# A change to a kernel

A Trainium2 kernel in raw Bass. Each change is traced through the code before it is run; then its result is given, and at the end why.

## The inputs

From the reference program:

~~~python
kernel_name = 'mk_perceiver_d1_seqx_r4_5a2f39'
~~~

The reference program's inputs, by name, type and shape:

~~~text
x: float32 [2, 256, 512]
ctx_2048: float32 [2, 4096, 512]
itok_BxS_0_1023: int32 [2, 256]
L0_xattn_W_kvc: float32 [512, 128]
L0_xattn_W_dq: float32 [512, 192]
L0_xattn_W_uq: float32 [192, 2048]
L0_xattn_W_qr: float32 [192, 1024]
L0_xattn_W_uk: float32 [128, 2048]
L0_xattn_W_kr: float32 [128, 64]
L0_xattn_W_uv: float32 [128, 2048]
L0_xattn_W_o: float32 [2048, 512]
L0_attn_Wq: float32 [512, 1024]
L0_attn_Wk: float32 [512, 512]
L0_attn_Wv: float32 [512, 512]
L0_attn_Wo: float32 [1024, 512]
L0_ffn_w_gate: float32 [1408, 512]
L0_ffn_w_up: float32 [1408, 512]
L0_ffn_w_down: float32 [512, 1408]
L0_ffn_up_reorder_index: int32 [512]
L0_ffn_down_reorder_index: int32 [1408]
~~~

## The kernel

This version passes the check below. Parts that the changes do not touch are left out, as marked.

~~~python
from contextlib import ExitStack
import numpy as np
import concourse.bass as bass
from concourse import mybir
F32 = mybir.dt.float32
BF16 = mybir.dt.bfloat16
I32 = mybir.dt.int32
U32 = mybir.dt.uint32
ALU = mybir.AluOpType
ACT = mybir.ActivationFunctionType
AX = mybir.AxisListType
P = 128
B, S, D = 2, 256, 512
LK = 4096
NT = B * S // P
TPB = S // P
DC = D // P
H, HD, KVC, QC, R = 16, 128, 128, 192, 64
QLO, QHI = P, QC - P
LOOKBACK = 8
WIN = LOOKBACK + 1
GQ = P // H
NG = P // GQ
GK = WIN * GQ
GN = 96
# ... lines 26 to 28 left out
NH, NKV, AD = 16, 8, 64
# ... lines 30 to 32 left out
VW = 66
FI = 1408
NB = FI // P
# ... lines 36 to 38 left out
NPC = NB + D // P
THALF = [(0, 6), (6, 5)]
ROUND = 1.5 * 2.0 ** 14
# ... lines 42 to 49 stand in the diff
class Banks:
    def __init__(self, tensors, done, read):
        self.tensors, self.done, self.read = tensors, done, read
        self.n, self.n_done, self.n_read = 0, [0] * len(tensors), [0] * len(tensors)
        self.slots = {}
    def take(self, key):
        assert key not in self.slots, key
        i = self.n % len(self.tensors)
        self.n += 1
        free = (self.read[i], self.n_read[i])
        self.n_done[i] += 1
        self.n_read[i] += 1
        s = Slot(self.tensors[i], free, (self.done[i], self.n_done[i]), (self.read[i], self.n_read[i]))
        self.slots[key] = s
        return s
class Own:
    def __init__(self, sem):
        self.sem, self.n = sem, 0
    def inc(self, ins):
        self.n += 1
        ins.then_inc(self.sem, 1)
# ... lines 71 to 81 left out
def turned(ti, point):
    def out(t, place):
        return [j // 3 - 1 for j in qsteps(t, place) if j and j % 3 == 0]
    if point == 0:
        return out(ti - 1, 9)[1:] + out(ti - 1, 10)[1:] if ti else []
    if point == 5:
        return (out(ti, 9) + out(ti, 10))[:1]
    return [p for place in {1: (0, 1), 2: (2, 3), 3: (4, 5), 4: (6, 7, 8)}[point] for p in out(ti, place)]
# ... lines 90 to 93 left out
class Arena:
    def __init__(self, nc, at):
        self.nc, self.at = nc, at
    def put(self, name, shape, dt=F32):
        size = int(np.prod(shape[1:])) * (2 if dt == BF16 else 4)
        t = self.nc.alloc_sbuf_tensor_at(name, shape, dt, offset=self.at)
        self.at += (size + 31) // 32 * 32
        return t
def build(nc, a, out):
    with ExitStack() as es:
        T, A, V, G, SP = nc.tensor, nc.scalar, nc.vector, nc.gpsimd, nc.sync
        def sem(name):
            return es.enter_context(nc.semaphore(name))
        banks = Banks([es.enter_context(nc.psum_tensor(f"ps{i}", [P, 512], F32)) for i in range(7)],
                      [sem(f"s_ps_done{i}") for i in range(7)], [sem(f"s_ps_read{i}") for i in range(7)])
        obank = Banks([es.enter_context(nc.psum_tensor("psO", [P, 512], F32))], [sem("s_po_done")], [sem("s_po_read")])
        at, ot_at = banks.slots, obank.slots
        m = Arena(nc, (nc.sbuf_base + 31) // 32 * 32)
        ident, identb = m.put("ident", [P, P]), m.put("identb", [P, P], BF16)
        x1, tab = m.put("x1", [P, NT * D]), m.put("tab", [P, NT * P])
        half, st, st_s = m.put("half", [P, 1]), m.put("st", [P, 12]), m.put("st_s", [P, 12])
        hN, hT = m.put("hN", [P, D]), m.put("hT", [P, D])
        segi = m.put("segi", [P, NT], I32)
        seg, beg, upos, bstart = (m.put(n, [P, NT]) for n in ("seg", "beg", "upos", "bstart"))
        idxc, idxr, di = m.put("idxc", [P, NT], I32), m.put("idxr", [P, NT], I32), m.put("di", [P, NB], I32)
        wsc = m.put("wsc", [P, 2 * NB + D // P])
        wst = [m.put(f"wst{i}", [P, 6]) for i in range(3)]
        tri = m.put("tri", [P, P])
# ... lines 122 to 160 stand in the diff
        xf, xm, xq, xqT = m.put("xf", [P, D]), m.put("xm", [P, D], BF16), m.put("xq", [P, D], BF16), m.put("xqT", [P, D], BF16)
        assert m.at <= at_fold
        m = Arena(nc, at_fold)
        wq = m.put("wq", [P, DC * NH * AD])
        assert m.at <= at_vo
        m = Arena(nc, at_vo)
        wao = m.put("wao", [P, 8 * D])
        wsg, wsu, wsd = m.put("wsg", [P, FI]), m.put("wsu", [P, FI]), m.put("wsd", [P, D])
# ... lines 169 to 185 left out
        v1 = [m.put(f"v{i}", [P, NKV * VW]) for i in range(NT)]
        g, t = [m.put(f"g{i}", [P, FW]) for i in range(2)] + [g2, g3], m.put("t", [P, FI])
# ... lines 188 to 190 left out
        qrows = nc.dram_tensor("q_rows", (NB, P, 2 * D), BF16).ap()
        qdown = nc.dram_tensor("q_down", (DC, P, FI), BF16).ap()
        scales = nc.dram_tensor("q_scales", (2 * NB + D // P, P), F32).ap()
# ... lines 194 to 200 stand in the diff
        s_var, s_rstd, s_hN = sem("s_var"), sem("s_rstd"), sem("s_hN")
# ... lines 202 to 208 stand in the diff
        s_xtop, s_xmag, s_xq = sem("s_xtop"), sem("s_xmag"), sem("s_xq")
        s_silu, s_gated = sem("s_silu"), sem("s_gated")
        s_ttop, s_tmag, s_tq, s_ot = sem("s_ttop"), sem("s_tmag"), sem("s_tq"), sem("s_ot")
        dve, act = Own(sem("s_dve_own")), Own(sem("s_act_own"))
        def take(key, ring=banks):
            ps = ring.take(key)
# ... lines 215 to 246 stand in the diff
            for k in range(DC):
                ins = T.transpose(ps.t[:, k * P:(k + 1) * P], hN[:, k * P:(k + 1) * P], ident[:])
            ins.then_inc(ps.done[0], 1)
        def pe_window_transposes(ti, s):
            for jj in range(3):
                ps = take(("wt", ti, 3 * s + jj))
                for k in range(DC):
                    o = (3 * s + jj) * D + k * P
                    ins = T.transpose(ps.t[:, k * P:(k + 1) * P], cg[:, o:o + P], ident[:])
                ins.then_inc(ps.done[0], 1)
        def pe_key_latents(ti, s):
            ps = take(("kl", ti, s))
            for jj in range(3):
                T.wait_ge(*at["wt", ti, 3 * s + jj].read)
            cb = ct[(3 * ti + s) % 2]
            matmuls([(ps.t[:, 0:3 * P], [(wkvc[:, k * KVC:(k + 1) * KVC], cb[:, k * 3 * P:(k + 1) * 3 * P])
# ... lines 263 to 268 stand in the diff
            for h in range(H):
                if turn and h == H // 2:
                    pe_turn(turned(ti + 1, 4))
                ins = T.matmul(po.t[:], ov[:, h, :], vo[:, h * D:(h + 1) * D], start=h == 0, stop=h == H - 1)
            ins.then_inc(po.done[0], 1)
            if turn:
                pe_turn(turned(ti + 1, 5))
        def pe_turn(pieces):
            for p in pieces:
                T.wait_ge(s_wout, p + 1)
                T.wait_ge(s_identb, 1)
                for n, (o, blocks) in enumerate(halves(p)):
                    ps = take(("wq", p, n))
                    pb = ps.t[:].bitcast(BF16)
                    for j in range(blocks):
                        ins = T.transpose(pb[:, j * P:(j + 1) * P], wm[p % 3][:, (o + j) * P:(o + j + 1) * P], identb[:])
                    ins.then_inc(ps.done[0], 1)
        def pe_cross(ti):
            T.wait_ge(ld["cg"], 16 * (ti + 1))
            pe_window_transposes(ti, 0)
            for s in range(3):
                if s < 2:
                    pe_window_transposes(ti, s + 1)
                else:
                    pe_h_transpose(("hT", ti), s_hN, ti)
                if ti == 0 and s == 0:
                    T.wait_ge(ld["wkvc"], 16)
# ... lines 296 to 301 stand in the diff
                for jj in range(3):
                    ins = T.transpose(ps.t[:, jj * P:(jj + 1) * P], rt[:, (3 * s + jj) * P:(3 * s + jj + 1) * P], ident[:])
                ins.then_inc(ps.done[0], 1)
# ... lines 305 to 328 stand in the diff
                ps = take(("kr", ti, s))
                T.wait_ge(*at["kl", ti, s].read)
                matmuls([(ps.t[:, 0:3 * P], [(wkr[:], kc[:, s * 3 * P:(s + 1) * 3 * P])])]).then_inc(ps.done[0], 1)
            pe_turn(turned(ti, 2))
            for n in range(4):
                ps = take(("qT", ti, n))
                T.wait_ge(s_qn, 2 * ti + n // 2 + 1)
                for i in range(4):
                    ins = T.transpose(ps.t[:, i * P:(i + 1) * P], qn[:, (4 * n + i) * P:(4 * n + i + 1) * P], ident[:])
                ins.then_inc(ps.done[0], 1)
            for n in range(4):
                ps = take(("kn", ti, n))
                for i in range(4):
                    g = 4 * n + i
                    ins = T.transpose(ps.t[0:GK, i * P:(i + 1) * P], kc[:, g * GK:(g + 1) * GK], ident[:])
                ins.then_inc(ps.done[0], 1)
            pe_turn(turned(ti, 3))
            for n in range(4):
                T.wait_ge(*at["qa", ti, n].read)
                T.wait_ge(*at["qT", ti, n].read)
            for s in range(3):
                T.wait_ge(*at["kr", ti, s].read)
# ... lines 351 to 357 stand in the diff
                          [(eg[:, g % (NG // MB) * P:(g % (NG // MB) + 1) * P], msk[:, g // (NG // MB) * GN:(g // (NG // MB) + 1) * GN]),
                           (qa[:, g * P:(g + 1) * P], kc[:, g * GK:g * GK + GN]),
                           (qr[:, g * P:(g + 1) * P], kr[:, g * GK:g * GK + GN])])
                         for i, g in enumerate(range(4 * n, 4 * n + 4))]).then_inc(ps.done[0], 1)
            if ti == NT - 1:
# ... lines 363 to 368 stand in the diff
            for n in range(4):
                if n < 3:
                    pe_weights_transposed(ti, n + 1)
                ps = take(("oc", ti, n))
# ... lines 373 to 376 left out
        def pe_weights_transposed(ti, n):
            ps = take(("pT", ti, n))
            T.wait_ge(s_prob, 4 * ti + n + 1)
            for i in range(4):
                ins = T.transpose(ps.t[0:GK, i * P:(i + 1) * P], pr[n][:, i * GK:(i + 1) * GK], ident[:])
            ins.then_inc(ps.done[0], 1)
        def pe_project_queries(i, n):
# ... lines 384 to 386 left out
            matmuls([(ps.t[:], [(hT[:, k * P:(k + 1) * P], wq[:, k * 1024 + n * 512:k * 1024 + (n + 1) * 512])
                                for k in range(DC)])]).then_inc(ps.done[0], 1)
        def pe_project_keys(i):
# ... lines 390 to 393 left out
            matmuls([(ps.t[:], [(hT[:, k * P:(k + 1) * P], wk[:, k * 512:(k + 1) * 512]) for k in range(DC)])]).then_inc(ps.done[0], 1)
        def pe_project_values(i):
# ... lines 396 to 398 left out
            matmuls([(ps.t[:], [(hT[:, k * P:(k + 1) * P], wv[:, k * 512:(k + 1) * 512]) for k in range(DC)])]).then_inc(ps.done[0], 1)
        def pe_project_transposes(i):
            for n in range(2):
                ps = take(("skT", i, n))
                T.wait_ge(s_sn, 3 * i + 1)
                for j in range(4):
                    ins = T.transpose(ps.t[:, j * P:(j + 1) * P], kn2[:, (4 * n + j) * P:(4 * n + j + 1) * P], ident[:])
                ins.then_inc(ps.done[0], 1)
            for n in range(2):
                ps = take(("sqT", i, n))
                T.wait_ge(s_sn, 3 * i + n + 2)
                for j in range(4):
                    ins = T.transpose(ps.t[:, j * P:(j + 1) * P], sn[:, (4 * n + j) * P:(4 * n + j + 1) * P], ident[:])
                ins.then_inc(ps.done[0], 1)
# ... lines 413 to 444 left out
        def pe_attention_transposes(i):
            for n in range(2):
                ps = take(("yT", i, n))
                T.wait_ge(*at["y", i, 3].read)
                for j in range(4):
                    ins = T.transpose(ps.t[:, j * P:(j + 1) * P], yn[:, (4 * n + j) * P:(4 * n + j + 1) * P], ident[:])
                ins.then_inc(ps.done[0], 1)
        def pe_attention_out(i):
# ... lines 453 to 457 left out
            matmuls([(ps.t[:], [(yT[:, k * P:(k + 1) * P], wao[:, k * D:(k + 1) * D]) for k in range(8)])]).then_inc(ps.done[0], 1)
        def pe_x_transposes(i):
# ... lines 460 to 462 left out
            for k in range(DC):
                ins = T.transpose(pb[:, k * P:(k + 1) * P], xq[:, k * P:(k + 1) * P], identb[:])
            ins.then_inc(ps.done[0], 1)
        def pe_ffn_in(i):
            for c in range(NCH):
                o, n = chunk(c)
                for key, qw in (("pg", qwg), ("pu", qwu)):
                    ps = take((key, i, c))
                    T.wait_ge(*at["xq", i].read)
                    if i == 0 and c == 0:
                        T.wait_ge(ld["qwg" if key == "pg" else "qwu"], 16)
                    wv_ = qw[:].rearrange("p (c k f) -> p c k f", c=NB, k=DC)
                    matmuls([(ps.t[:, 0:n], [(xqT[:, k * P:(k + 1) * P], wv_[:, o // P:(o + n) // P, k, :])
                                             for k in range(DC)])]).then_inc(ps.done[0], 1)
        def pe_t_transposes(i):
            for n, (o, blocks) in enumerate(THALF):
# ... lines 479 to 481 left out
                for j in range(blocks):
                    ins = T.transpose(pb[:, j * P:(j + 1) * P], tq[:, (o + j) * P:(o + j + 1) * P], identb[:])
                ins.then_inc(ps.done[0], 1)
        def pe_ffn_out(i):
            po = take(("pd", i), obank)
# ... lines 487 to 489 left out
                T.wait_ge(*at["tq", i, n].read)
            wv_ = qwd[:].rearrange("p (c k f) -> p c k f", c=DC, k=NB)
# ... lines 492 to 503 stand in the diff
            pe_project_queries(0, 0)
            pe_project_queries(0, 1)
            pe_project_values(0)
            pe_h_transpose(("shT", 1), s_hN_s, 1)
            pe_turn(turned(NT, 0))
            pe_output_projection(NT - 1, False)
# ... lines 510 to 574 left out
            pe_t_transposes(3)
            pe_ffn_out(3)
# ... lines 577 to 582 stand in the diff
                    cb = ct[(3 * ti + m // 3) % 2]
                    if 3 * ti + m // 3 >= 2:
# ... lines 585 to 587 left out
                    copy_out(cb[:].rearrange("p (k j q) -> p k j q", k=DC, j=3)[:, :, m % 3, :], ps,
                             ps.t[:].rearrange("p (k q) -> p k q", k=DC))
                if m == 4:
                    act_turned(turned(ti, 0))
# ... lines 592 to 597 stand in the diff
                    if ti:
                        A.wait_ge(*at["kr", ti - 1, s].read)
                    copy_out(rtT[:].rearrange("p (g j q) -> p j g q", g=NG, j=WIN)[:, 3 * s:3 * s + 3], ps,
# ... lines 601 to 620 stand in the diff
            act_turned(turned(ti, 3))
            act_quant(qtops(ti, 5))
            for n in range(4):
                A.wait_ge(*at["sc", ti, n].read)
                A.activation(pr[n][:], pr[n][:], ACT.Exp, scale=XSCALE).then_inc(s_exp, 1)
                if n:
                    act_quant(qtops(ti, 5 + n))
            if ti == NT - 1:
                A.wait_ge(*at["qc", NT - 1].done)
# ... lines 630 to 669 left out
        def act_unit(i, u):
            no = unit_no(i, u)
            x = px[no % 3]
            if no == 0:
                A.wait_ge(*ot_at["xo", NT - 1].done)
# ... lines 675 to 697 left out
        def act_silu(i):
            for c in range(NCH):
                n = chunk(c)[1]
                A.wait_ge(*at["pg", i, c].read)
                A.activation(g[c][:, 0:n], g[c][:, 0:n], ACT.Silu).then_inc(s_silu, 1)
        def act_t_magnitude(i):
# ... lines 704 to 706 left out
            for o, blocks in THALF:
                e = slice(o * P, (o + blocks) * P)
                A.activation(tm[:, e], t[:, e], ACT.Abs, scale=ts[i % 2][:, 4:5]).then_inc(s_tmag, 1)
        def act_t_transposed(i):
            if i:
                A.wait_ge(*ot_at["pd", i - 1].done)
            for n, (o, blocks) in enumerate(THALF):
# ... lines 714 to 725 stand in the diff
            act_project_values(0)
            act_turned(turned(NT, 0))
# ... lines 728 to 773 left out
        def copy_in(dst, ps, src):
            V.wait_ge(*ps.done)
            V.tensor_copy(dst, src).then_inc(ps.read[0], 1)
# ... lines 777 to 799 left out
        def dve_indices():
# ... lines 801 to 810 left out
            dve.inc(V.tensor_tensor(upos[:], seg[:], beg[:], ALU.subtract))
            V.wait_ge(ld["ident"], 16)
# ... lines 813 to 818 stand in the diff
                    xin = x1[:, ti * D:(ti + 1) * D]
                    if ti:
                        V.wait_ge(*at["hT", ti - 1].done)
                    else:
                        V.wait_ge(ld["x1"], 16)
                    dve_layer_norm(xin, st, hN, s_var, s_rstd, s_hN, ti)
                if s < 3:
                    for m in range(3 * s, 3 * s + 3):
                        if not on_act("wt", m):
# ... lines 828 to 831 left out
                            copy_in(ct[(3 * ti + s) % 2][:].rearrange("p (k j q) -> p k j q", k=DC, j=3)[:, :, m % 3, :], ps,
                                    ps.t[:].rearrange("p (k q) -> p k q", k=DC))
                if s:
                    ps = at["kl", ti, s - 1]
                    if ti:
                        V.wait_ge(*at["kn", ti - 1, 3].done)
                    copy_in(kc[:, 0:NG * GK].rearrange("p (g j q) -> p j g q", g=NG, j=WIN)[:, 3 * s - 3:3 * s], ps,
# ... lines 839 to 844 stand in the diff
            uc = upos[:, ti:ti + 1]
            V.tensor_scalar(mtmp[:, 0:GK], pat[:, GK:], uc, NEG, ALU.is_gt, ALU.mult)
            dve.inc(V.tensor_scalar(mtmp[:, GK:], pat[:, GK:], uc, -float(LOOKBACK), ALU.subtract, ALU.is_lt))
            V.wait_ge(dve.sem, dve.n)
            dve.inc(V.scalar_tensor_tensor(mtmp[:, GK:], mtmp[:, GK:], NEG, mtmp[:, 0:GK], ALU.mult, ALU.add))
            V.wait_ge(dve.sem, dve.n)
            if ti == 0:
                V.wait_ge(s_zero, 1)
            for b in range(MB):
                r = slice(b * P // MB, (b + 1) * P // MB)
                ins = V.tensor_tensor(msk[r, b * GN:b * GN + GK], mtmp[r, GK:], pat[r, 0:GK], ALU.add)
            ins.then_inc(s_msk, 1)
            for s in range(3):
                if not on_act("rt", s):
                    ps = at["rt", ti, s]
                    copy_in(rtT[:].rearrange("p (g j q) -> p j g q", g=NG, j=WIN)[:, 3 * s:3 * s + 3], ps,
                            ps.t[:, 0:3 * P].rearrange("p (j g q) -> p j g q", j=3, g=NG))
            if ti == 0:
                V.wait_ge(ld["tab"], 16)
            for n in range(2):
                if 2 * ti + n:
                    V.wait_ge(s_qn, 2 * ti + n)
                dve_rope(at["qr", ti, n], 8, tab[:, ti * P:ti * P + AD], tab[:, ti * P + AD:ti * P + 2 * AD], ra, rb, s_rot)
# ... lines 868 to 874 stand in the diff
                V.wait_ge(*at["rt", ti, s].read)
                V.wait_ge(*ps.done)
                rv = rtT[:, s * 3 * P:(s + 1) * 3 * P]
                V.tensor_tensor(kr[:, s * 3 * P:(s + 1) * 3 * P], ps.t[:, 0:3 * P], rv, ALU.mult).then_inc(ps.read[0], 1)
            for n in range(4):
                if not on_act("qT", n):
                    ps = at["qT", ti, n]
                    copy_in(by_hq(qr, 4 * n, 4), ps, ps.t[:].rearrange("p (h q) -> p h q", h=4))
# ... lines 883 to 885 left out
            for n in range(4):
                p, s, ps = pr[n], sm[n], at["sc", ti, n]
                sv = ps.t[:, 0:4 * GN].rearrange("p (g k) -> p g k", g=4)[:, :, 0:GK]
                pv = p[:].rearrange("p (g k) -> p g k", g=4)
# ... lines 890 to 894 left out
                V.tensor_tensor(pv, sv, s[:, 0:4].unsqueeze(2).to_broadcast([P, 4, GK]), ALU.subtract).then_inc(ps.read[0], 1)
                dve_quant(ti, 6 + n)
                V.wait_ge(s_exp, 4 * ti + n + 1)
                dve.inc(V.tensor_reduce(s[:, 4:8], pv, AX.X, ALU.add))
                V.wait_ge(dve.sem, dve.n)
                V.reciprocal(s[:, 8:12], s[:, 4:8]).then_inc(s_rec, 1)
# ... lines 901 to 946 left out
        def dve_self_norm(i):
            if i:
                V.wait_ge(*at["shT", i - 1].done)
            else:
                V.wait_ge(*at["hT", NT - 1].done)
# ... lines 952 to 1078 left out
            V.wait_ge(*po.read)
            V.tensor_tensor(ot[:], ot[:], xin, ALU.add).then_inc(s_ot, 1)
        def vector_program():
# ... lines 1082 to 1097 stand in the diff
            dve_self_rope(0, 1)
            dve_self_rope(0, 2)
            dve_self_norm(1)
            dve_output_projection(NT - 1)
# ... lines 1102 to 1168 left out
        def pool_rstd(st, var, rstd, no):
            G.wait_ge(var, no + 1)
            G.tensor_tensor(st[:, 9:10], st[:, 8:9], half[:], ALU.pow).then_inc(rstd, 1)
        def pool_gather(ti):
            if ti == 0:
                G.wait_ge(s_idx, 2)
            else:
                G.wait_ge(*at["wt", ti - 1, 8].done)
            G.indirect_dma_start(cg[:], None, a["ctx"].rearrange("b s d -> (b s) d"),
                                 bass.IndirectOffsetOnAxis(ap=idxc[:, ti:ti + 1], axis=0)).then_inc(ld["cg"], 16)
            if ti:
                G.wait_ge(*at["rt", ti - 1, 2].done)
            G.indirect_dma_start(rt[:], None, a["ktab"],
                                 bass.IndirectOffsetOnAxis(ap=idxr[:, ti:ti + 1], axis=0)).then_inc(ld["rt"], 16)
        def pool_rope(ps, dst, ra_, rb_, first, rot, made):
            av = ra_[:].rearrange("p (h d) -> p h d", h=8)
            bv = rb_[:].rearrange("p (h d) -> p h d", h=8)
            G.wait_ge(rot, 2 * first)
            G.wait_ge(*ps.read)
            G.tensor_tensor(dst.rearrange("p (h c d) -> p h c d", h=8, c=2), av.unsqueeze(2).to_broadcast([P, 8, 2, AD]),
# ... lines 1189 to 1194 stand in the diff
                pool_quant(ti, place)
            for n in range(2):
                if ti:
                    G.wait_ge(*at["qT", ti - 1, 3].done)
                pool_rope(at["qr", ti, n], qn[:, n * 1024:(n + 1) * 1024], ra, rb, 2 * ti + n + 1, s_rot, s_qn)
            pool_quant(ti, 4)
            pool_quant(ti, 5)
            for n in range(4):
                pv = pr[n][:].rearrange("p (g k) -> p g k", g=4)
                G.wait_ge(s_rec, 4 * ti + n + 1)
                G.tensor_tensor(pv, pv, sm[n][:, 8:12].unsqueeze(2).to_broadcast([P, 4, GK]), ALU.mult).then_inc(s_prob, 1)
            for place in range(6, 11):
                pool_quant(ti, place)
        def pool_rows(p):
            if p >= 3:
                G.wait_ge(s_wout, p - 2)
            else:
                G.wait_ge(ld["di"], 16)
            G.indirect_dma_start(wr[p % 3][:, 0:2 * D], None, a["w_gu"],
                                 bass.IndirectOffsetOnAxis(ap=di[:, p:p + 1], axis=0)).then_inc(ld_wr[p % 3], 16)
# ... lines 1215 to 1218 left out
        def pool_self_rope(i, n):
# ... lines 1220 to 1223 left out
            G.wait_ge(s_srot, 2 * j + 2)
            G.wait_ge(*ps.read)
            if n == 0:
                if i:
                    G.wait_ge(*at["skT", i - 1, 1].done)
                G.tensor_tensor(kn2[:].rearrange("p (h c d) -> p h c d", h=8, c=2), av.unsqueeze(2).to_broadcast([P, 8, 2, AD]),
                                bv.unsqueeze(2).to_broadcast([P, 8, 2, AD]), ALU.add).then_inc(s_sn, 1)
            else:
                if i:
                    G.wait_ge(*at["sqT", i - 1, n - 1].done)
                G.tensor_tensor(sn[:, (n - 1) * 512:n * 512], sa[j % 2][:], sbb[j % 2][:], ALU.add).then_inc(s_sn, 1)
        def pool_mask(i, u):
            no = unit_no(i, u)
            G.wait_ge(s_px, no + 1)
            if no == 0:
                G.wait_ge(ld["tri"], 16)
            if i % TPB:
                x = px[no % 3][:].rearrange("p (h k q) -> p h k q", k=2, q=P)[:, :, 1, :]
                G.tensor_tensor(x, x, tri[:].unsqueeze(1).to_broadcast([P, 4, P]), ALU.mult).then_inc(s_tri, 1)
            else:
                x = px[no % 3][:].rearrange("p (h q) -> p h q", q=P)
                G.tensor_tensor(x, x, tri[:].unsqueeze(1).to_broadcast([P, 8, P]), ALU.mult).then_inc(s_tri, 1)
# ... lines 1246 to 1264 stand in the diff
            G.wait_ge(*at["kn", NT - 1, 3].done)
            for v in v1:
                ins = G.memset(v[:].rearrange("p (x w) -> p x w", w=VW)[:, :, AD:], 1.0)
            ins.then_inc(s_v1, 1)
# ... lines 1269 to 1299 left out
        def sp_down(p):
            SP.wait_ge(s_wout, p - 2)
            r = (p - NB) * P
            SP.dma_start(wr[p % 3][:], a["w_down"][r:r + P, :]).then_inc(ld_wd[p % 3], 16)
        def sp_piece(p):
# ... lines 1305 to 1307 left out
            for n in range(len(halves(p))):
                SP.wait_ge(*at["wq", p, n].read)
            if p < NB:
# ... lines 1311 to 1341 stand in the diff
            SP.wait_ge(*at["wt", NT - 1, 8].done)
            SP.dma_start(wk[:].rearrange("p (k n) -> p k n", k=DC), a["Wk"].rearrange("(k p) n -> p k n", p=P)).then_inc(ld["wk"], 16)
            SP.wait_ge(*at["rt", NT - 1, 2].done)
            SP.dma_start(wv[:].rearrange("p (k n) -> p k n", k=DC), a["Wv"].rearrange("(k p) n -> p k n", p=P)).then_inc(ld["wv"], 16)
            sp_piece(11)
            SP.wait_ge(*at["qa", NT - 1, 3].done)
            SP.dma_start(wq[:].rearrange("p (k n) -> p k n", k=DC), a["Wq"].rearrange("(k p) n -> p k n", p=P)).then_inc(ld["wq"], 16)
# ... lines 1349 to 1355 left out
            SP.wait_ge(*at["sc", NT - 1, 3].done)
            for j, (w, name) in enumerate(((qwg, "qwg"), (qwu, "qwu"))):
                SP.dma_start(w[:].rearrange("p (c f) -> p c f", c=NB), qrows[:, :, j * D:(j + 1) * D].rearrange("c p f -> p c f")).then_inc(ld[name], 16)
            SP.dma_start(qwd[:].rearrange("p (c f) -> p c f", c=DC), qdown.rearrange("c p f -> p c f")).then_inc(ld["qwd"], 16)
            SP.wait_ge(*ot_at["xo", NT - 1].done)
# ... lines 1361 to 1365 left out
            SP.dma_start(wsd[:], scales[2 * NB:, :].rearrange("c p -> (c p)").unsqueeze(0).to_broadcast([P, D])).then_inc(ld["wsd"], 16)
# ... lines 1367 to 1369 left out
            SP.wait_ge(stored, 16 * NT)
# ... lines 1371 to 1416 left out
~~~

## The check

Each version is built for the chip and then run in the instruction-level simulator with its race detector on. The run must end, and the outputs must be finite and agree with the reference within bounds. A version can fail by a data race, a semaphore race, a deadlock, NaN or inf, wrong values, a read of memory that it has not written, or a refusal by the build. The simulator fills memory that was never written with NaN and refuses most reads of bytes that still belong to an earlier tile. The race detector takes semaphore waits and drains, with what follows from them, as order. Queue order serves between TensorE's matmuls and transposes, except in the row-tile case below; on another engine it does not order a compute instruction's write after an earlier compute instruction's read, whatever the distance. It also counts as data races, when nothing orders them, two engines on one PSUM bank and 32-partition quadrant, reads included; two matmuls from different row tiles of one tiling mode into one bank and quadrant; and two Pool instructions in which different Q7 cores both read or both write the same 16 partitions, the cores being counted from each operand's start partition. A wait on an engine's compute instruction covers its earlier compute instructions. Most reads of SBUF or PSUM bytes last written under another tensor's name are refused, padding included.

## Change 1, to the kernel above

~~~diff
--- before.py
+++ after.py
@@ -42,8 +42,11 @@
 FP8_MAX = 448.0
 EPS = 1e-5
 HG = 4
+NP = H // 2
+NHG = H // HG
+PW = 3 * P
 SMALL = 19264
-QSTEPS = [[1, 1, 1, 1, 1, 1, 0, 0, 0, 0, 0]] + [[1, 1, 1, 0, 1, 1, 1, 1, 1, 0, 5]] * 2 + [[1, 1, 1, 0, 1, 1, 1, 1, 1, 0, 6]]
+QSTEPS = [[0, 0, 0, 0, 1, 1, 1, 1, 1, 1, 0]] + [[1, 1, 1, 0, 1, 1, 1, 1, 1, 0, 5]] * 2 + [[1, 1, 1, 0, 1, 1, 1, 1, 1, 0, 6]]
 class Slot:
     def __init__(self, t, free, done, read):
         self.t, self.free, self.done, self.read = t, free, done, read
@@ -122,39 +125,51 @@
         at_rows = m.at
         cg, rt = m.put("cg", [P, WIN * D]), m.put("rt", [P, WIN * 2 * R])
         at_quant = m.at
-        wr = [m.put(f"wr{i}", [P, FI]) for i in range(3)]
+        wr = [m.put("wr0", [P, FI])]
+        at_wr1 = m.at
+        wr.append(m.put("wr1", [P, FI]))
+        at_wr2 = m.at
+        wr.append(m.put("wr2", [P, FI]))
         wm = [m.put(f"wm{i}", [P, FI], BF16) for i in range(2)]
         at_fold = m.at
-        g_lo, g_hi = m.put("g_lo", [P, H * KVC]), m.put("g_hi", [P, H * KVC])
+        gq, uq_hi = m.put("gq", [P, NP * PW]), m.put("uq_hi", [P, NP * P])
         at_vo = m.at
         vo = m.put("vo", [P, H * D])
         at_small = m.at
-        wqr_lo, wqr_hi = m.put("wqr_lo", [P, H * R]), m.put("wqr_hi", [P, H * R])
-        wdq, wkvc, wkr = m.put("wdq", [P, DC * QC]), m.put("wkvc", [P, DC * KVC]), m.put("wkr", [P, 2 * R])
+        wqr_lo, wqr_hi = m.put("wqr_lo", [P, H * R]), m.put("wqr_hi", [P, H * R // 2])
+        wdq, wkvc, wkr = m.put("wdq", [P, DC * 2 * P]), m.put("wkvc", [P, DC * KVC]), m.put("wkr", [P, 2 * R])
         pat, mtmp = m.put("pat", [P, 2 * GK]), m.put("mtmp", [P, 2 * GK])
         msk = m.put("msk", [P, MB * GN], BF16)
         wm.append(m.put("wm2", [P, FI], BF16))
         m.at = at_small + SMALL
         at_tiles = m.at
         kn = m.put("kn", [P, NG * KVC])
+        at_pt = m.at
         pt = [m.put(f"pt{i}", [P, 4 * P]) for i in range(2)]
         pr = [m.put(f"pr{i}", [P, 4 * GK]) for i in range(4)]
         sm = [m.put(f"sm{i}", [P, 12]) for i in range(4)]
+        at_oc = m.at
         oc = m.put("oc", [P, P * H])
         at_scores = m.at
         qc = m.put("qc", [P, 2 * P])
         ct = [m.put(f"ct{i}", [P, DC * 3 * P]) for i in range(2)]
-        kc, kr = m.put("kc", [P, NG * GK + GN - GK]), m.put("kr", [P, NG * GK + GN - GK])
+        kc = m.put("kc", [P, NG * GK + GN - GK])
+        at_kr = m.at
+        kr = m.put("kr", [P, NG * GK + GN - GK])
         rtT = m.put("rtT", [P, WIN * P])
+        at_qa = m.at
         qa, qr, qn = (m.put(n, [P, P * H]) for n in ("qa", "qr", "qn"))
         ra, rb = m.put("ra", [P, 512]), m.put("rb", [P, 512])
         eg = m.put("eg", [P, NG // MB * P], BF16)
         assert m.at <= nc.sbuf_usable_end
-        m = Arena(nc, at_tiles)
-        wset = [dict(uq_lo=m.put(f"uq_lo{s}", [P, HG * HD]), uq_hi=m.put(f"uq_hi{s}", [QHI, HG * HD]),
-                     uk=m.put(f"uk{s}", [KVC, HG * HD]), uv=m.put(f"uv{s}", [KVC, HG * HD]),
-                     wo=m.put(f"wo{s}", [HD, HG * D])) for s in range(2)]
-        tw = [m.put(f"tw{i}", [P, 2 * P + QC]) for i in range(2)]
+        uq_lo = Arena(nc, at_tiles).put("uq_lo", [P, H * HD])
+        uk, uv = Arena(nc, at_pt).put("uk", [KVC, H * HD]), Arena(nc, at_oc).put("uv", [KVC, H * HD])
+        m = Arena(nc, at_qa)
+        wo = [m.put(f"wo{g}", [HD, HG * D]) for g in range(NHG - 1)] + [Arena(nc, at_kr).put("wo3", [HD, HG * D])]
+        m = Arena(nc, at_wr2)
+        tw = [m.put(f"tw{i}", [P, PW + 2 * P]) for i in range(2)]
+        m = Arena(nc, at_wr1)
+        uvT = [m.put(f"uvT{i}", [P, HG * HD]) for i in range(2)]
         m = Arena(nc, at_rows)
         wk, wv = m.put("wk", [P, DC * NKV * AD]), m.put("wv", [P, DC * NKV * AD])
         qwu, qwd = m.put("qwu", [P, DC * FI], BF16), m.put("qwd", [P, NB * D], BF16)
@@ -194,7 +209,7 @@
         ld = {n: sem("s_ld_" + n) for n in (
             "ident", "segi", "bstart", "pat", "wdq", "x1", "tab", "wkvc", "wkr", "wqr", "wq", "wk", "wv", "wao", "tri", "cg", "rt", "di",
             "qwg", "qwu", "qwd", "wsg", "wsu", "wsd")}
-        ld_w = [{n: sem(f"s_ld_{n}{s}") for n in ("uq_lo", "uq_hi", "uk", "uv", "wo")} for s in range(2)]
+        ld_w = [{n: sem(f"s_ld_{n}{g}") for n in ("uq_lo", "uq_hi", "uk", "uv", "wo")} for g in range(NHG)]
         ld_wr, ld_wd = [sem(f"s_ld_wr{i}") for i in range(3)], [sem(f"s_ld_wd{i}") for i in range(3)]
         put_wb, put_sc = [sem(f"s_put_wb{i}") for i in range(3)], sem("s_put_sc")
         stored = sem("s_stored")
@@ -202,7 +217,7 @@
         s_var_s, s_rstd_s, s_hN_s = sem("s_var_s"), sem("s_rstd_s"), sem("s_hN_s")
         s_var_f, s_rstd_f, s_xscale = sem("s_var_f"), sem("s_rstd_f"), sem("s_xscale")
         s_idx, s_eg, s_zero, s_msk, s_qn = sem("s_idx"), sem("s_eg"), sem("s_zero"), sem("s_msk"), sem("s_qn")
-        s_rot, s_exp, s_rec, s_prob, s_qcz = sem("s_rot"), sem("s_exp"), sem("s_rec"), sem("s_prob"), sem("s_qcz")
+        s_rot, s_exp, s_rec, s_prob = sem("s_rot"), sem("s_exp"), sem("s_rec"), sem("s_prob")
         s_identb, s_v1, s_srot, s_sn = sem("s_identb"), sem("s_v1"), sem("s_srot"), sem("s_sn")
         s_px, s_tri = sem("s_px"), sem("s_tri")
         s_wtop, s_wmag, s_wadd, s_wout, s_wsc = (sem(n) for n in ("s_wtop", "s_wmag", "s_wadd", "s_wout", "s_wsc"))
@@ -215,32 +230,57 @@
             if ps.free[1]:
                 T.wait_ge(*ps.free)
             return ps
-        def by_hq(buf, h0, n):
-            return buf[:].rearrange("p (q h) -> p h q", h=H)[:, h0:h0 + n, :]
+        def by_hq(buf, h0, n, step=1):
+            return buf[:].rearrange("p (q h) -> p h q", h=H)[:, h0:h0 + (n - 1) * step + 1:step, :]
+        def gq_lo(h):
+            return gq[:, h // 2 * PW + h % 2 * P:h // 2 * PW + (h % 2 + 1) * P]
+        def gq_hi(h):
+            return gq[h % 2 * QHI:(h % 2 + 1) * QHI, h // 2 * PW + 2 * P:(h // 2 + 1) * PW]
         def matmuls(parts):
             for o, terms in parts:
                 for n, (l, rh) in enumerate(terms):
                     ins = T.matmul(o, l, rh, start=n == 0, stop=n == len(terms) - 1)
             return ins
-        def pe_head_transposes(h):
-            s, e, r = h // HG % 2, h % HG * HD, h // HG // 2 + 1
-            ps = take(("tr", h))
-            for k, o, n in (("uq_lo", 0, P), ("uq_hi", P, QHI), ("uk", QC, P), ("uv", QC + P, P)):
-                if h % HG == 0:
-                    T.wait_ge(ld_w[s][k], 16 * r)
-                ins = T.transpose(ps.t[:, o:o + n], wset[s][k][:, e:e + HD], ident[0:n, 0:n])
+        def pe_query_transposes(j):
+            g = 2 * j // HG
+            ps = take(("uq", j))
+            for i, k in enumerate(("uq_lo", "uq_lo", "uq_hi")):
+                if 2 * j % HG == 0 and i != 1:
+                    T.wait_ge(ld_w[g][k], 16 if k == "uq_lo" else 32)
+                src = uq_lo[:, (2 * j + i) * HD:(2 * j + i + 1) * HD] if i < 2 else uq_hi[:, j * P:(j + 1) * P]
+                ins = T.transpose(ps.t[:, i * P:(i + 1) * P], src, ident[:])
             ins.then_inc(ps.done[0], 1)
-        def pe_head_fold(h):
-            s, e, r = h // HG % 2, h % HG * D, h // HG // 2 + 1
-            t = tw[h % 2]
-            pg = take(("g", h))
-            T.wait_ge(*at["tr", h].read)
-            matmuls([(pg.t[:, 0:P], [(t[:, 0:P], t[:, QC:QC + P])]),
-                     (pg.t[0:QHI, P:2 * P], [(t[:, P:QC], t[:, QC:QC + P])])]).then_inc(pg.done[0], 1)
-            pv = take(("vo", h))
-            if h % HG == 0:
-                T.wait_ge(ld_w[s]["wo"], 16 * r)
-            matmuls([(pv.t[:], [(t[:, QC + P:QC + 2 * P], wset[s]["wo"][:, e:e + D])])]).then_inc(pv.done[0], 1)
+            ps = take(("uk", j))
+            if 2 * j % HG == 0:
+                T.wait_ge(ld_w[g]["uk"], 16)
+            for i in range(2):
+                ins = T.transpose(ps.t[:, i * P:(i + 1) * P], uk[:, (2 * j + i) * HD:(2 * j + i + 1) * HD], ident[:])
+            ins.then_inc(ps.done[0], 1)
+        def pe_query_fold(j):
+            t = tw[j % 2]
+            ps = take(("g", j))
+            T.wait_ge(*at["uq", j].read)
+            T.wait_ge(*at["uk", j].read)
+            for i in range(2):
+                T.matmul(ps.t[:, i * P:(i + 1) * P], t[:, i * P:(i + 1) * P], t[:, PW + i * P:PW + (i + 1) * P], start=True, stop=True)
+            for i in range(2):
+                ins = T.matmul(ps.t[i * QHI:(i + 1) * QHI, 2 * P:PW], t[:, 2 * P + i * QHI:2 * P + (i + 1) * QHI],
+                               t[:, PW + i * P:PW + (i + 1) * P], start=True, stop=True, tile_position=(0, i * QHI))
+            ins.then_inc(ps.done[0], 1)
+        def pe_value_transposes(g):
+            ps = take(("uv", g))
+            T.wait_ge(ld_w[g]["uv"], 16)
+            for i in range(HG):
+                h = g * HG + i
+                ins = T.transpose(ps.t[:, i * P:(i + 1) * P], uv[:, h * HD:(h + 1) * HD], ident[:])
+            ins.then_inc(ps.done[0], 1)
+        def pe_output_fold(g):
+            T.wait_ge(*at["uv", g].read)
+            T.wait_ge(ld_w[g]["wo"], 16)
+            for i in range(HG):
+                ps = take(("vo", g * HG + i))
+                T.matmul(ps.t[:], uvT[g % 2][:, i * HD:(i + 1) * HD], wo[g][:, i * D:(i + 1) * D],
+                         start=True, stop=True).then_inc(ps.done[0], 1)
         def pe_h_transpose(key, made, no):
             ps = take(key)
             T.wait_ge(made, no + 1)
@@ -263,6 +303,9 @@
                                          for k in range(DC)])]).then_inc(ps.done[0], 1)
         def pe_output_projection(ti, turn):
             po = take(("xo", ti), obank)
+            if ti == 0:
+                T.wait_ge(*at["vo", H - 2].read)
+                T.wait_ge(*at["vo", H - 1].read)
             for n in range(4):
                 T.wait_ge(*at["oc", ti, n].read)
             ov = oc[:].rearrange("p (q h) -> p h q", h=H)
@@ -296,6 +339,10 @@
                 pe_key_latents(ti, s)
                 if s == 0:
                     pe_turn(turned(ti, 0))
+            if ti == 0:
+                for g in range(1, NHG):
+                    pe_value_transposes(g)
+                    pe_output_fold(g)
             T.wait_ge(ld["rt"], 16 * (ti + 1))
             for s in range(3):
                 ps = take(("rt", ti, s))
@@ -305,24 +352,33 @@
             pq = take(("qc", ti))
             T.wait_ge(*at["hT", ti].read)
             if ti == 0:
-                T.wait_ge(ld["wdq"], 16)
-            matmuls([(pq.t[:, 0:P], [(wdq[:, k * QC:k * QC + QLO], hT[:, k * P:(k + 1) * P]) for k in range(DC)]),
-                     (pq.t[0:QHI, P:2 * P], [(wdq[:, k * QC + QLO:(k + 1) * QC], hT[:, k * P:(k + 1) * P])
-                                             for k in range(DC)])]).then_inc(pq.done[0], 1)
+                T.wait_ge(ld["wdq"], 32)
+            matmuls([(pq.t[:, n * P:(n + 1) * P], [(wdq[:, (2 * k + n) * P:(2 * k + n + 1) * P], hT[:, k * P:(k + 1) * P])
+                                                   for k in range(DC)]) for n in range(2)]).then_inc(pq.done[0], 1)
             pe_turn(turned(ti, 1))
             if ti == 0:
-                T.wait_ge(ld["wqr"], 32)
-                T.wait_ge(s_qcz, 1)
+                T.wait_ge(ld["wqr"], 48)
+            ps = [take(("qr", ti, n)) for n in range(2)]
+            T.wait_ge(*pq.read)
             for n in range(2):
-                ps = take(("qr", ti, n))
-                T.wait_ge(*pq.read)
-                matmuls([(ps.t[:], [(qc[:, 0:P], wqr_lo[:, n * 512:(n + 1) * 512]),
-                                    (qc[:, P:2 * P], wqr_hi[:, n * 512:(n + 1) * 512])])]).then_inc(ps.done[0], 1)
-            for n in range(4):
-                ps = take(("qa", ti, n))
-                matmuls([(ps.t[:, i * P:(i + 1) * P],
-                          [(g_lo[:, h * P:(h + 1) * P], qc[:, 0:P]), (g_hi[:, h * P:(h + 1) * P], qc[:, P:2 * P])])
-                         for i, h in enumerate(range(4 * n, 4 * n + 4))]).then_inc(ps.done[0], 1)
+                T.matmul(ps[n].t[:], qc[:, 0:P], wqr_lo[:, n * 512:(n + 1) * 512], start=True, stop=False)
+            for n in range(2):
+                r = slice(n * QHI, (n + 1) * QHI)
+                T.matmul(ps[n].t[:], qc[r, P:2 * P], wqr_hi[r, :], start=False, stop=True,
+                         tile_position=(n * QHI, 0)).then_inc(ps[n].done[0], 1)
+            if ti == 0:
+                T.wait_ge(*at["g", NP - 1].read)
+            for m in range(2):
+                ps = [take(("qa", ti, 2 * m + n)) for n in range(2)]
+                for n in range(2):
+                    for i in range(4):
+                        T.matmul(ps[n].t[:, i * P:(i + 1) * P], gq_lo(8 * m + 2 * i + n), qc[:, 0:P], start=i == 0, stop=False)
+                for i in range(4):
+                    for n in range(2):
+                        ins = T.matmul(ps[n].t[:, i * P:(i + 1) * P], gq_hi(8 * m + 2 * i + n), qc[n * QHI:(n + 1) * QHI, P:2 * P],
+                                       start=False, stop=i == 3, tile_position=(n * QHI, 0))
+                        if i == 3:
+                            ins.then_inc(ps[n].done[0], 1)
             if ti == 0:
                 T.wait_ge(ld["wkr"], 48)
             for s in range(3):
@@ -351,7 +407,7 @@
             T.wait_ge(s_msk, ti + 1)
             if ti == 0:
                 T.wait_ge(s_eg, 1)
-                T.wait_ge(s_zero, 1)
+                T.wait_ge(s_zero, 2)
             for n in range(4):
                 ps = take(("sc", ti, n))
                 matmuls([(ps.t[:, i * GN:(i + 1) * GN],
@@ -363,6 +419,8 @@
                 pe_h_transpose(("shT", 0), s_hN_s, 0)
             if ti:
                 pe_output_projection(ti - 1, True)
+            else:
+                pe_turn(turned(0, 4) + turned(0, 5))
             for n in range(4):
                 T.wait_ge(*at["kn", ti, n].read)
             pe_weights_transposed(ti, 0)
@@ -492,12 +550,13 @@
             matmuls([(po.t[:], [(tqT[:, k * P:(k + 1) * P], wv_[:, :, k, :]) for k in range(NB)])]).then_inc(po.done[0], 1)
         def tensor_program():
             T.wait_ge(ld["ident"], 16)
-            pe_head_transposes(0)
-            for h in range(H):
-                if h + 1 < H:
-                    pe_head_transposes(h + 1)
-                pe_head_fold(h)
-            T.wait_ge(*at["vo", H - 1].read)
+            pe_query_transposes(0)
+            for j in range(NP):
+                if j + 1 < NP:
+                    pe_query_transposes(j + 1)
+                pe_query_fold(j)
+            pe_value_transposes(0)
+            pe_output_fold(0)
             for ti in range(NT):
                 pe_cross(ti)
             pe_project_keys(0)
@@ -577,6 +636,17 @@
         def copy_out(dst, ps, src):
             A.wait_ge(*ps.done)
             A.activation(dst, src, ACT.Copy).then_inc(ps.read[0], 1)
+        def act_query_fold(j):
+            if j >= 2:
+                A.wait_ge(*at["g", j - 2].done)
+            copy_out(tw[j % 2][:, 0:PW], at["uq", j], at["uq", j].t[:, 0:PW])
+            copy_out(tw[j % 2][:, PW:], at["uk", j], at["uk", j].t[:, 0:2 * P])
+        def act_output_fold(g):
+            if g >= 2:
+                A.wait_ge(*at["vo", (g - 1) * HG - 1].done)
+            copy_out(uvT[g % 2][:], at["uv", g], at["uv", g].t[:])
+            for h in range(g * HG, (g + 1) * HG, 2):
+                copy_out(vo[:, h * D:(h + 1) * D], at["vo", h], at["vo", h].t[:])
         def act_cross(ti):
             for m in range(9):
                 if on_act("wt", m):
@@ -592,6 +662,9 @@
                 if m % 3 == 2 and m > 2:
                     act_quant(qtops(ti, m // 3 - 1))
             copy_out(hT[:], at["hT", ti], at["hT", ti].t[:])
+            if ti == 0:
+                for g in range(1, NHG):
+                    act_output_fold(g)
             for s in range(3):
                 if on_act("rt", s):
                     ps = at["rt", ti, s]
@@ -601,20 +674,19 @@
                              ps.t[:, 0:3 * P].rearrange("p (j g q) -> p j g q", j=3, g=NG))
             pq = at["qc", ti]
             A.wait_ge(*pq.done)
-            A.activation(qc[:, 0:P], pq.t[:, 0:P], ACT.Copy)
-            A.activation(qc[0:QHI, P:2 * P], pq.t[0:QHI, P:2 * P], ACT.Copy).then_inc(pq.read[0], 1)
+            A.activation(qc[:], pq.t[:, 0:2 * P], ACT.Copy).then_inc(pq.read[0], 1)
             act_turned(turned(ti, 1))
             act_quant(qtops(ti, 2) + qtops(ti, 3))
             for n in (0, 2):
                 ps = at["qa", ti, n]
-                copy_out(by_hq(qa, 4 * n, 4), ps, ps.t[:].rearrange("p (h q) -> p h q", h=4))
+                copy_out(by_hq(qa, 8 * (n // 2) + n % 2, 4, 2), ps, ps.t[:].rearrange("p (h q) -> p h q", h=4))
             act_quant(qtops(ti, 4))
             act_turned(turned(ti, 2))
             for n in (0, 2):
                 ps = at["qT", ti, n]
                 copy_out(by_hq(qr, 4 * n, 4), ps, ps.t[:].rearrange("p (h q) -> p h q", h=4))
             if ti == 0:
-                A.wait_ge(s_zero, 1)
+                A.wait_ge(s_zero, 2)
             for n in (0, 2):
                 ps = at["kn", ti, n]
                 copy_out(kn[0:GK, n * 512:(n + 1) * 512], ps, ps.t[0:GK, :])
@@ -714,12 +786,11 @@
                 ps = at["tq", i, n]
                 copy_out(tqT[:, o * P:(o + blocks) * P], ps, ps.t[:].bitcast(BF16)[:, 0:blocks * P])
         def scalar_program():
-            for h in range(H):
-                ps = at["tr", h]
-                if h >= 2:
-                    A.wait_ge(*at["vo", h - 2].done)
-                copy_out(tw[h % 2][:], ps, ps.t[:, 0:2 * P + QC])
-            A.wait_ge(*at["vo", H - 1].read)
+            for g in range(NHG):
+                A.dma_start(uk[:, g * HG * HD:(g + 1) * HG * HD], a["W_uk"][:, g * HG * HD:(g + 1) * HG * HD]).then_inc(ld_w[g]["uk"], 16)
+            for j in range(NP):
+                act_query_fold(j)
+            act_output_fold(0)
             for ti in range(NT):
                 act_cross(ti)
             A.wait_ge(*at["kn", NT - 1, 3].done)
@@ -813,6 +884,9 @@
             dve.inc(V.tensor_reduce(mtmp[:, 0:P // MB], ident[:].rearrange("p (b q) -> p q b", b=MB), AX.X, ALU.add))
             V.wait_ge(dve.sem, dve.n)
             V.tensor_copy(eg[:].rearrange("p (q h) -> p q h", h=H), mtmp[:, 0:P // MB].unsqueeze(2).to_broadcast([P, P // MB, H])).then_inc(s_eg, 1)
+        def dve_output_fold(g):
+            for h in range(g * HG + 1, (g + 1) * HG, 2):
+                copy_in(vo[:, h * D:(h + 1) * D], at["vo", h], at["vo", h].t[:])
         def dve_cross(ti):
             for s in range(4):
                 if s == 1:
@@ -839,6 +913,8 @@
                             ps.t[:, 0:3 * P].rearrange("p (j g q) -> p j g q", j=3, g=NG))
                 dve_quant(ti, s)
             if ti == 0:
+                for g in range(1, NHG):
+                    dve_output_fold(g)
                 V.wait_ge(ld["pat"], 16)
             else:
                 V.wait_ge(*at["sc", ti - 1, 3].done)
@@ -868,7 +944,7 @@
             for n in range(4):
                 if not on_act("qa", n):
                     ps = at["qa", ti, n]
-                    copy_in(by_hq(qa, 4 * n, 4), ps, ps.t[:].rearrange("p (h q) -> p h q", h=4))
+                    copy_in(by_hq(qa, 8 * (n // 2) + n % 2, 4, 2), ps, ps.t[:].rearrange("p (h q) -> p h q", h=4))
                     dve_quant(ti, 4 + n // 2)
             for s in range(3):
                 ps = at["kr", ti, s]
@@ -1082,16 +1158,10 @@
             dve_indices()
             V.wait_ge(ld["ident"], 16)
             V.tensor_copy(identb[:], ident[:]).then_inc(s_identb, 1)
-            V.wait_ge(s_zero, 1)
-            for h in range(H):
-                ps = at["g", h]
-                V.wait_ge(*ps.done)
-                V.tensor_copy(g_lo[:, h * P:(h + 1) * P], ps.t[:, 0:P])
-                V.tensor_copy(g_hi[0:QHI, h * P:(h + 1) * P], ps.t[0:QHI, P:2 * P]).then_inc(ps.read[0], 1)
-                ps = at["vo", h]
-                copy_in(vo[:, h * D:(h + 1) * D], ps, ps.t[:])
-            V.wait_ge(*at["vo", H - 1].read)
-            V.memset(qc[QHI:, P:], 0.0).then_inc(s_qcz, 1)
+            for j in range(NP):
+                ps = at["g", j]
+                copy_in(gq[:, j * PW:(j + 1) * PW], ps, ps.t[:, 0:PW])
+            dve_output_fold(0)
             for ti in range(NT):
                 dve_cross(ti)
             dve_self_rope(0, 0)
@@ -1189,6 +1259,11 @@
                             bv.unsqueeze(2).to_broadcast([P, 8, 2, AD]), ALU.add).then_inc(made, 1)
         def pool_cross(ti):
             pool_rstd(st, s_var, s_rstd, ti)
+            if ti == 0:
+                G.wait_ge(*at["vo", H - 1].done)
+                G.memset(kr[:, NG * GK:], 0.0).then_inc(s_zero, 1)
+                pool_rows(1)
+                pool_rows(2)
             if ti + 1 < NT:
                 pool_gather(ti + 1)
             for place in range(4):
@@ -1246,19 +1321,14 @@
         def gpsimd_program():
             G.memset(half[:], -0.5)
             pool_gather(0)
-            G.memset(g_hi[:], 0.0)
-            G.memset(wqr_hi[:], 0.0)
             G.memset(msk[:], 0.0).then_inc(s_zero, 1)
-            G.wait_ge(*at["vo", H - 1].read)
+            G.memset(kc[:, NG * GK:], 0.0)
+            G.wait_ge(*at["g", NP - 1].done)
             G.memset(kn[:], 0.0)
             for t in pt:
                 G.memset(t[:], 0.0)
-            for t in (kc, kr):
-                ins = G.memset(t[:, NG * GK:], 0.0)
-            ins.then_inc(s_zero, 1)
             pool_rows(0)
-            pool_rows(1)
-            pool_rows(2)
+            G.wait_ge(s_zero, 1)
             for ti in range(NT):
                 pool_cross(ti)
             pool_rstd(st_s, s_var_s, s_rstd_s, 0)
@@ -1311,31 +1381,39 @@
                 SP.dma_start(qrows[p], wm[p % 3][:, 0:2 * D]).then_inc(put_wb[p % 3], 16)
             else:
                 SP.dma_start(qdown[p - NB], wm[p % 3][:]).then_inc(put_wb[p % 3], 16)
+        def sp_heads(g):
+            c = slice(g * HG * HD, (g + 1) * HG * HD)
+            SP.dma_start(uv[:, c], a["W_uv"][:, c]).then_inc(ld_w[g]["uv"], 16)
+            SP.dma_start(wo[g][:].rearrange("p (h d) -> p h d", h=HG), a["W_o"][c, :].rearrange("(h p) d -> p h d", p=HD)).then_inc(ld_w[g]["wo"], 16)
         def sync_program():
             SP.dma_start(ident[:], a["eye"]).then_inc(ld["ident"], 16)
             SP.dma_start(segi[:], a["itok"].rearrange("b (t p) -> p (b t)", p=P)).then_inc(ld["segi"], 16)
             SP.dma_start(bstart[:], a["bstart"]).then_inc(ld["bstart"], 16)
+            for g in range(NHG):
+                c = slice(g * HG * HD, (g + 1) * HG * HD)
+                SP.dma_start(uq_lo[:, c], a["W_uq"][0:QLO, c]).then_inc(ld_w[g]["uq_lo"], 16)
+                hi = a["W_uq"][QLO:QC, c].rearrange("r (j i n) -> r i j n", i=2, n=HD)
+                for i in range(2):
+                    SP.dma_start(uq_hi[i * QHI:(i + 1) * QHI, g * HG * HD // 2:(g + 1) * HG * HD // 2].rearrange("r (j n) -> r j n", n=HD),
+                                 hi[:, i]).then_inc(ld_w[g]["uq_hi"], 16)
+            sp_heads(0)
+            SP.dma_start(wkvc[:].rearrange("p (k n) -> p k n", k=DC), a["W_kvc"].rearrange("(k p) n -> p k n", p=P)).then_inc(ld["wkvc"], 16)
+            SP.dma_start(x1[:].rearrange("p (t d) -> p t d", t=NT), a["x"].rearrange("b (t p) d -> p (b t) d", p=P)).then_inc(ld["x1"], 16)
+            sp_heads(1)
             SP.dma_start(di[:], a["d_idx"].rearrange("(c p) -> p c", p=P)).then_inc(ld["di"], 16)
-            for g in range(H // HG):
-                s, col = g % 2, g * HG * HD
-                for k, src in (("uq_lo", a["W_uq"][0:QLO, col:col + HG * HD]), ("uq_hi", a["W_uq"][QLO:QC, col:col + HG * HD]),
-                               ("uk", a["W_uk"][:, col:col + HG * HD]), ("uv", a["W_uv"][:, col:col + HG * HD]),
-                               ("wo", a["W_o"][col:col + HG * HD, :].rearrange("(h p) d -> p h d", p=HD))):
-                    if g >= 2:
-                        SP.wait_ge(*at["vo" if k == "wo" else "tr", HG * (g - 2) + HG - 1].done)
-                    w = wset[s][k]
-                    SP.dma_start(w[:].rearrange("p (h d) -> p h d", h=HG) if k == "wo" else w[:], src).then_inc(ld_w[s][k], 16)
             SP.dma_start(pat[:], a["pat"]).then_inc(ld["pat"], 16)
-            SP.dma_start(wdq[:].rearrange("p (k n) -> p k n", k=DC), a["W_dq"].rearrange("(k p) n -> p k n", p=P)).then_inc(ld["wdq"], 16)
-            SP.dma_start(x1[:].rearrange("p (t d) -> p t d", t=NT), a["x"].rearrange("b (t p) d -> p (b t) d", p=P)).then_inc(ld["x1"], 16)
+            sp_heads(2)
+            wd = wdq[:].rearrange("p (k n) -> p k n", k=DC)
+            SP.dma_start(wd[:, :, 0:QC], a["W_dq"].rearrange("(k p) n -> p k n", p=P)).then_inc(ld["wdq"], 16)
+            SP.dma_start(wd[:, :, QC:], a["W_dq"][:, QLO:QC].rearrange("(k p) n -> p k n", p=P)).then_inc(ld["wdq"], 16)
+            sp_heads(3)
+            SP.dma_start(wqr_lo[:], a["W_qr"][0:QLO, :]).then_inc(ld["wqr"], 16)
+            for n in range(2):
+                SP.dma_start(wqr_hi[n * QHI:(n + 1) * QHI, :], a["W_qr"][QLO:QC, n * 512:(n + 1) * 512]).then_inc(ld["wqr"], 16)
             SP.dma_start(tab[:].rearrange("p (t d) -> p t d", t=NT), a["qtab"].rearrange("(t p) d -> p t d", p=P)).then_inc(ld["tab"], 16)
-            SP.dma_start(wkvc[:].rearrange("p (k n) -> p k n", k=DC), a["W_kvc"].rearrange("(k p) n -> p k n", p=P)).then_inc(ld["wkvc"], 16)
             SP.dma_start(wkr[:, 0:R], a["W_kr"]).then_inc(ld["wkr"], 16)
             SP.dma_start(wkr[:, R:R + R // 2], a["W_kr"][:, R // 2:R]).then_inc(ld["wkr"], 16)
             SP.dma_start(wkr[:, R + R // 2:2 * R], a["W_kr"][:, 0:R // 2]).then_inc(ld["wkr"], 16)
-            SP.dma_start(wqr_lo[:], a["W_qr"][0:QLO, :]).then_inc(ld["wqr"], 16)
-            SP.wait_ge(s_zero, 1)
-            SP.dma_start(wqr_hi[0:QHI, :], a["W_qr"][QLO:QC, :]).then_inc(ld["wqr"], 16)
             SP.dma_start(tri[:], a["tri"]).then_inc(ld["tri"], 16)
             for p in range(11):
                 sp_piece(p)
~~~

### Trace

**Step 1, the hunks in order.**
- Constants: NP=8, NHG=4, PW=384. QSTEPS row 0 moves its six steps from places 0-5 to places 4-9.
- Buffers: gq and uq_hi replace g_lo and g_hi. wqr_hi is halved and wdq widened. New overlays are uq_lo on kn, uk on pt/pr, uv on oc, wo0-2 on qa/qr/qn, wo3 on kr/rtT, tw on wr2 and uvT on wr1.
- Semaphores: ld_w has 4 sets of 5, s_qcz is gone, and s_zero now counts to 2.
- PE: helpers by_hq, gq_lo and gq_hi; query transposes and folds by pair; value folds by group, with groups 1-3 inside pe_cross(0); xo(0) waits for vo; qc is duplicated; qr and qa use row tiles; pe_turn for ti=0.
- ACT: act_query_fold, act_output_fold, one qc copy, strided qa copies, uk DMAs.
- DVE: gq copies, odd vo copies, strided qa copies.
- Pool: memsets reordered, pool_rows(1) and (2) moved.
- SP: loads reordered, most waits gone.

**Step 2, bytes.** gq takes 8·384·4=12288 and uq_hi 4096, so 16384, equal to the old pair and to wq. The small area loses 2048 and gains 1024, and at_tiles stays anchored by SMALL. uq_lo is 8192, exactly kn. uk is 8192, while pt+pr+sm span 4096+4608+256=8960. uv is 8192, equal to oc. wo0-2 are 8192 each, equal to qa, qr and qn. wo3 is 8192 inside kr 4704 + rtT 4608 = 9312. tw is 2·2560=5120 and uvT 4096, both under 5632. Everything fits, and kc, qc and ct are untouched.

**Step 3, query load and transposes.** For j=0, PE waits uq_lo at 16 and uq_hi at 32 (two DMAs), then uk at 16. For j=2 g becomes 1, and for j=6 g is 3; odd j reuse the group. hi[:, i] delivers heads 2j+i into partitions i·64, so one transpose yields columns 2P+i·64 for head i. This agrees with `t[:, 2 * P + i * QHI:...]`. Wait counts equal the increments.

**Step 4, pair fold.** The last two matmuls write partitions 0-63 and 64-127 of columns 256-383, with tile_position (0,0) and (0,64). Both use row tile 0, so no row-tile conflict arises in the bank. Their start flags clear bits but not the data of columns 0-255. DVE copies all 384 columns, matching gq_lo and gq_hi. For tw reuse, ACT waits g j-2 done before j=2 onward.

**Step 5, ring in the prologue.** Takes are uq0=0, uk0=1, uq1=2, uk1=3, g0=4, uq2=5, uk2=6, g1=7 on bank 0 (released by the uq0 copy), uq3=8 on bank 1, uq4=11 on bank 4 (released by the DVE copy of g0). ACT at j=2 needs g0 done, which needs only the copies of j=0. There is no cycle.

**Step 6, value fold.** uvT[g%2] is reused at g=2 after `at["vo", (g - 1) * HG - 1]`, which is vo3, and at g=3 after vo7. Both are the last reader. ACT takes even heads and DVE odd ones, each in its own bank. xo(0) waits vo14 read and vo15 read, one per engine, and each covers that engine's earlier copies.

**Step 7, can groups 1-3 deadlock in pe_cross(0)?** PE arrives after kl 2. ACT is past wt and hT. DVE is past kl 2, since its loop consumes it at s=3. The layer norm needs s_rstd, and Pool executes `pool_rstd(st, s_var, s_rstd, ti)` before waiting for vo15 done. The order holds.

**Step 8, overlays and names.** kn and pt memsets follow `at["g", NP - 1].done`, behind all uq_lo and uk transposes. kr padding follows vo15 done, the last reader of wo3. rtT is written after rt done, later on PE than vo15. qa, qr, qn and oc are written after matmuls that come later still; for qn the chain is qr done, DVE rope, Pool. pool_rows(1) and (2) overwrite uvT and tw after vo15 done. The kn, kr, kc and pt bytes read later are rewritten under their own names.

**Step 9, s_zero.** The first increment is the msk memset, and `G.wait_ge(s_zero, 1)` separates it from the second. DVE's wait at 1 needs msk only. PE and ACT wait at 2, and the second increment covers the kc, kn, pt and kr memsets. DVE's own kn copies are reached through the s_rstd chain, raised after the kn memset. The removed DVE wait served g_hi, which no longer exists.

**Step 10, qc and qr.** wdq columns 192-255 repeat QLO:QC, so the n=1 matmul fills both 64-partition halves with the high part. The qr high terms use rows n·64 for both operands and go to ps[n]. One bank sees only one 64-row tile, after a full-row matmul. The Trainium skill names different row tiles meeting in one bank × quadrant as the danger. Here the two 64-row tiles of one mode use distinct banks. wqr reaches 48 with three DMAs.

**Step 11, qa.** ps[n] holds heads 8m+2i+n. start is set only at i=0, clearing the bank; columns for i=1..3 find clear bits and overwrite. The Trainium skill's PSUM page describes exactly that idiom. High terms accumulate afterwards, row tile n only into ps[n]. For slot 3 the copy gives h0=9 and step 2: heads 9, 11, 13, 15, which matches m=1, n=1. Slot 0 gives 0, 2, 4, 6. The bank ring is qc k, qr k+1 and k+2, qa k+3 to k+6, with kr at k+7 reusing the read qc bank. A turned piece shifts this by one with no cycle.

**Step 12, QSTEPS.** Row 0 still has six steps, 46 in all. j=3 now falls in place 7, so turned(0,4)=[0] and turned(0,5)=[]. PE gains the call in the else branch. DVE places 6+n and Pool range(6,11) are unconditional. Row 1 already turns at place 7 (j=12), so the dependency shape is exercised. Does ACT turn point 4 at ti=0, and handle place 9? Those lines are left out, so this stays open.

**Step 13, SP and the rest.** SP loads target bytes with no earlier user, so the lost waits guarded nothing that remains. The wq load still waits qa NT-1. Nine more semaphores leave the visible count below the 256 on the core, of which some are reserved.

**Step 14, weighing.** No printed line yields a fault. The riskiest new access is the kr padding and rtT over wo3, closed by `G.wait_ge(*at["vo", H - 1].done)` and PE order before rt. Second is the row-tiled qa, closed by the parity split over banks. The residual risk is a hang if ACT's unseen point 4 is skipped at ti=0. The forecast is a pass.

Verdict before the run: it passes the check (chance of passing: 77 in 100).

### Result

The version passed the check. It also gave the right result on a Trainium2 chip.

## Why change 1 passed

A near version failed with a data race:

~~~text
RaceCondition: Single-core race (core 0)
READ(half_53) without proper synchronization with prior op WRITE(half_53) which is Pool instruction #5, but this READ is only synchronized with Pool instructions through #4.
Prior Instruction I-4713 :  PL Memset out=[dt.float32@half_53_set:[[1, 128], [1, 1]]] mode=Const constant=3204448256 
Current Instruction I-4732 :  PL TensorTensor wait:S[s_var]>=1 out=[dt.float32@st_54_set+9:[[12, 128], [1, 1]]] in=[dt.float32@st_54_set+8:[[12, 128], [1, 1]], dt.float32@half_53_set:[[1, 128], [1, 1]]] op=AluOpType.pow  update:S[s_rstd]++1
~~~

From that version to this one:

~~~diff
--- before.py
+++ after.py
@@ -373,9 +373,9 @@
                 for n in range(2):
                     for i in range(4):
-                        T.matmul(ps[n].t[:, i * P:(i + 1) * P], gq_lo(8 * m + 2 * i + n), qc[:, 0:P], start=True, stop=False)
+                        T.matmul(ps[n].t[:, i * P:(i + 1) * P], gq_lo(8 * m + 2 * i + n), qc[:, 0:P], start=i == 0, stop=False)
                 for i in range(4):
                     for n in range(2):
                         ins = T.matmul(ps[n].t[:, i * P:(i + 1) * P], gq_hi(8 * m + 2 * i + n), qc[n * QHI:(n + 1) * QHI, P:2 * P],
-                                       start=False, stop=True, tile_position=(n * QHI, 0))
+                                       start=False, stop=i == 3, tile_position=(n * QHI, 0))
                         if i == 3:
                             ins.then_inc(ps[n].done[0], 1)
@@ -1329,4 +1329,5 @@
                 G.memset(t[:], 0.0)
             pool_rows(0)
+            G.wait_ge(s_zero, 1)
             for ti in range(NT):
                 pool_cross(ti)
~~~

The place that could most easily have broken is `half`. Pool writes it with `G.memset(half[:], -0.5)` and reads it on the same engine in `pool_rstd`, as an operand of `ALU.pow`.

In the passing kernel, DVE ran `V.wait_ge(s_zero, 1)` before its fold copies, and Pool then ran `G.wait_ge(*at["vo", H - 1].read)`. That chain covered the early memset. The change removes both waits.

Pool's new wait, `G.wait_ge(*at["g", NP - 1].done)`, leads to PE and to what PE had waited for, none of it a Pool memset. DVE raises `s_var` before any wait of its own on `s_zero`.

The added `G.wait_ge(s_zero, 1)` before `pool_cross` restores the order. The msk memset that raises `s_zero` is issued after the memset of `half`, and by the check's stated rule a wait on an engine's compute instruction covers its earlier compute instructions.

The near version lacks that line. It also sets `start=True` on all four low matmuls of a `qa` bank, so by the Trainium skill's PSUM page each would clear the bits of the ones before it, and the high terms of `i` = 0 to 2 would overwrite instead of add. The message is not about that second difference. It names the pair: I-4713, the Memset of `half`, and I-4732, the TensorTensor with `S[s_var]>=1`, synchronized with Pool only through #4 while the write is #5. The message decides the case: Pool queue order alone was not accepted for this read after a write.

The trace in hindsight. The outcome was right, but the trace never tested the deciding pair. Step 9 quoted `G.wait_ge(s_zero, 1)` and credited it only with separating two increments; it also orders the write of `half` before `pool_rstd`. Step 9 is false in "The removed DVE wait served g_hi, which no longer exists": that wait, passed on through vo 15 read, also ordered the memset of `half`. Step 7 placed `pool_rstd` before the vo15 wait without asking what covers its operand. Step 14 named kr padding and row-tiled qa as the main risks and left `half` out. Step 1 is false in "s_zero now counts to 2": the earlier kernel already raised it twice, by the msk memset and after the `kc` and `kr` memsets, and what changed is that PE and ACT now wait for 2. The byte sums, bank ring, 46 steps and nine semaphores recount correctly. Step 12 left ACT's turn at point 4 open, on left-out lines; the completed run settles that there is no hang.

To carry over. When a change removes or reroutes a cross-engine wait that Pool relied on, list every earlier Pool write it covered, small constants such as `half` included, and find the wait that now stands before each Pool read.
